# Attention phase: the rotated and transposed q and k reach the stacked operand tiles through double-buffered DRAM scratch instead of many SBUF-to-SBUF copies

A Trainium2 kernel in raw Bass, reviewed for correctness before it was run.

## The reference

~~~python
import numpy as np
import jax
import jax.numpy as jnp
def _softmax(x, axis=-1):
    return jax.nn.softmax(x, axis=axis)
def _gelu(x):
    return jax.nn.gelu(x, approximate=True)
def _silu(x):
    return jax.nn.silu(x)
def _sigmoid(x):
    return jax.nn.sigmoid(x)
def _layernorm(x, axis=-1, eps=1e-05):
    m = jnp.mean(x, axis=axis, keepdims=True)
    v = jnp.var(x, axis=axis, keepdims=True)
    return (x - m) / jnp.sqrt(v + eps)
def _scatter_add(tgt, idx, src, axis=0):
    return tgt.at[idx].add(src)
def _segment_sum(src, seg, n):
    return jax.ops.segment_sum(src, seg, n)
kernel_name = 'mk_flamingo_gated_d1_seqx_r4_c3582e'
def setup_inputs(seed: int=0):
    np.random.seed(seed)
    _w = jnp.asarray
    def _rec_inputs():
        import jax
        import jax.numpy as jnp
        _rk = jax.random.key(seed)
        x = 7.22e-05 + 1 * jax.random.normal(jax.random.fold_in(_rk, 1), (16, 256, 512), jnp.float32)
        _lenS = 256 - jax.random.randint(jax.random.fold_in(_rk, 7), (16,), 0, max(1, 256 // 4) + 1, jnp.int32)
        _lenS2 = 256 - jax.random.randint(jax.random.fold_in(_rk, 8), (16,), 0, max(1, 256 // 4) + 1, jnp.int32)
        _ctx_1024P = jax.random.normal(jax.random.fold_in(_rk, 11), (16, 16, 256), jnp.float32)
        _ctx_1024c = jax.random.dirichlet(jax.random.fold_in(_rk, 511), 0.3 * jnp.ones((16,), jnp.float32), (16, 256))
        _ctx_1024t = jnp.einsum('bsk,bkd->bsd', _ctx_1024c, _ctx_1024P)
        _ctx_1024t = _ctx_1024t * jax.lax.rsqrt(jnp.mean(jnp.square(_ctx_1024t)) + 1e-12) * 0.953939
        ctx_1024 = -1.39393e-06 + 0.999914 * (_ctx_1024t + 0.3 * jax.random.normal(jax.random.fold_in(_rk, 611), (16, 256, 256), jnp.float32))
        fside_BxSx2_0 = jax.random.uniform(jax.random.fold_in(_rk, 12), (16, 256, 2), jnp.float32, 0.0, 0.999707)
        _g = jax.random.normal(jax.random.fold_in(_rk, 9001), (2, 1), jnp.float32)
        _g = jnp.sign(_g) * jnp.maximum(jnp.abs(_g), 1.0) + (_g == 0) * 1.0
        g_xattn = _g[0]
        g_ffn = _g[1]
        return (x, ctx_1024, fside_BxSx2_0, g_xattn, g_ffn)
    x, ctx_1024, fside_BxSx2_0, g_xattn, g_ffn = _rec_inputs()
    def _L0_xattn_setup():
        import jax, jax.numpy as jnp
        import numpy as np
        DIM = 512
        CTX_DIM = 256
        N_HEADS = 32
        HEAD_DIM = DIM // N_HEADS
        POS_DIM = 2
        B, N, CTXN = (2, 512, 512)
        ROPE_BASE = 10000.0
        def apply_axial_rope(x, pos):
            b, n, h, d = x.shape
            p = pos.shape[-1]
            dpa = d // p
            half = dpa // 2
            freqs = ROPE_BASE ** (-jnp.arange(half, dtype=x.dtype) / half)
            ang = pos[..., :, None] * freqs
            cos = jnp.cos(ang)[:, :, None, :, :]
            sin = jnp.sin(ang)[:, :, None, :, :]
            xr = x.reshape(b, n, h, p, half, 2)
            x1, x2 = (xr[..., 0], xr[..., 1])
            out = jnp.stack([x1 * cos - x2 * sin, x1 * sin + x2 * cos], axis=-1)
            return out.reshape(b, n, h, d)
        key = jax.random.key(seed)
        ks = jax.random.split(key, 8)
        x = jax.random.normal(ks[0], (B, N, DIM), jnp.float32)
        ctx = jax.random.normal(ks[1], (B, CTXN, CTX_DIM), jnp.float32)
        pos_map = jax.random.uniform(ks[2], (B, N, POS_DIM), jnp.float32)
        ctx_pos_map = jax.random.uniform(ks[3], (B, CTXN, POS_DIM), jnp.float32)
        Wq = jax.random.normal(ks[4], (DIM, DIM), jnp.float32) / np.sqrt(DIM)
        Wkv = jax.random.normal(ks[5], (CTX_DIM, 2 * DIM), jnp.float32) / np.sqrt(CTX_DIM)
        Wout = jax.random.normal(ks[6], (DIM, DIM), jnp.float32) / np.sqrt(DIM)
        bout = jnp.zeros((DIM,), jnp.float32)
        return {'x': x, 'ctx': ctx, 'pos_map': pos_map, 'ctx_pos_map': ctx_pos_map, 'Wq': Wq, 'Wkv': Wkv, 'Wout': Wout, 'bout': bout}
    _L0_xattn_all = _L0_xattn_setup()
    _L0_xattn_in = {k: v for k, v in _L0_xattn_all.items() if k in ('Wq', 'Wkv', 'Wout', 'bout')}
    del _L0_xattn_all
    def _L0_ffn_setup():
        import jax, jax.numpy as jnp
        import numpy as np
        HID = 512
        INTER = 2048
        NEXP = 8
        TOPK = 2
        EPS = 1e-05
        def _mock_fused_moe(x, selected_experts, routing_weights, expert_weight):
            y = jnp.einsum('bsh,hd->bsd', x, expert_weight)
            scale = routing_weights.sum(axis=-1, keepdims=True)
            return y * scale
        key = jax.random.key(seed)
        ks = jax.random.split(key, 6)
        s = lambda fan_in: 1.0 / np.sqrt(fan_in)
        return {'hidden_states': jax.random.normal(ks[0], (4, 1024, HID), dtype=jnp.float32), 'gate_w': jax.random.uniform(ks[1], (HID, NEXP), jnp.float32, -s(HID), s(HID)), 'up_w': jax.random.uniform(ks[2], (HID, INTER), jnp.float32, -s(HID), s(HID)), 'down_w': jax.random.uniform(ks[3], (INTER, HID), jnp.float32, -s(INTER), s(INTER)), 'expert_weight': jax.random.normal(ks[4], (HID, HID), dtype=jnp.float32), 'ln_gamma': jnp.ones((HID,), jnp.float32), 'ln_beta': jnp.zeros((HID,), jnp.float32)}
    _L0_ffn_all = _L0_ffn_setup()
    _L0_ffn_in = {k: v for k, v in _L0_ffn_all.items() if k in ('gate_w', 'up_w', 'down_w', 'expert_weight', 'ln_gamma', 'ln_beta')}
    del _L0_ffn_all
    return {'x': x, 'ctx_1024': ctx_1024, 'fside_BxSx2_0': fside_BxSx2_0, 'g_xattn': g_xattn, 'g_ffn': g_ffn, 'L0_xattn_Wq': _L0_xattn_in['Wq'], 'L0_xattn_Wkv': _L0_xattn_in['Wkv'], 'L0_xattn_Wout': _L0_xattn_in['Wout'], 'L0_xattn_bout': _L0_xattn_in['bout'], 'L0_ffn_gate_w': _L0_ffn_in['gate_w'], 'L0_ffn_up_w': _L0_ffn_in['up_w'], 'L0_ffn_down_w': _L0_ffn_in['down_w'], 'L0_ffn_expert_weight': _L0_ffn_in['expert_weight'], 'L0_ffn_ln_gamma': _L0_ffn_in['ln_gamma'], 'L0_ffn_ln_beta': _L0_ffn_in['ln_beta']}
def reference(x, ctx_1024, fside_BxSx2_0, g_xattn, g_ffn, L0_xattn_Wq, L0_xattn_Wkv, L0_xattn_Wout, L0_xattn_bout, L0_ffn_gate_w, L0_ffn_up_w, L0_ffn_down_w, L0_ffn_expert_weight, L0_ffn_ln_gamma, L0_ffn_ln_beta):
    import jax
    import jax.numpy as jnp
    def _L0_xattn_ref(x, ctx, pos_map, ctx_pos_map, Wq, Wkv, Wout, bout):
        import jax, jax.numpy as jnp
        import numpy as np
        DIM = 512
        CTX_DIM = 256
        N_HEADS = 32
        HEAD_DIM = DIM // N_HEADS
        POS_DIM = 2
        B, N, CTXN = (2, 512, 512)
        ROPE_BASE = 10000.0
        def apply_axial_rope(x, pos):
            b, n, h, d = x.shape
            p = pos.shape[-1]
            dpa = d // p
            half = dpa // 2
            freqs = ROPE_BASE ** (-jnp.arange(half, dtype=x.dtype) / half)
            ang = pos[..., :, None] * freqs
            cos = jnp.cos(ang)[:, :, None, :, :]
            sin = jnp.sin(ang)[:, :, None, :, :]
            xr = x.reshape(b, n, h, p, half, 2)
            x1, x2 = (xr[..., 0], xr[..., 1])
            out = jnp.stack([x1 * cos - x2 * sin, x1 * sin + x2 * cos], axis=-1)
            return out.reshape(b, n, h, d)
        b, n, _ = x.shape
        ctx_n = ctx.shape[1]
        q = (x @ Wq).reshape(b, n, N_HEADS, HEAD_DIM)
        k, v = jnp.split(ctx @ Wkv, 2, axis=-1)
        k = k.reshape(b, ctx_n, N_HEADS, HEAD_DIM)
        v = v.reshape(b, ctx_n, N_HEADS, HEAD_DIM)
        q = apply_axial_rope(q, pos_map)
        k = apply_axial_rope(k, ctx_pos_map)
        scale = 1.0 / np.sqrt(HEAD_DIM).astype(np.float32)
        logits = jnp.einsum('bqhd,bkhd->bhqk', q, k) * scale
        w = jax.nn.softmax(logits, axis=-1)
        attn = jnp.einsum('bhqk,bkhd->bqhd', w, v)
        attn = attn.reshape(b, n, N_HEADS * HEAD_DIM)
        return attn @ Wout + bout
    def _L0_ffn_ref(hidden_states, gate_w, up_w, down_w, expert_weight, ln_gamma, ln_beta):
        import jax, jax.numpy as jnp
        import numpy as np
        HID = 512
        INTER = 2048
        NEXP = 8
        TOPK = 2
        EPS = 1e-05
        def _mock_fused_moe(x, selected_experts, routing_weights, expert_weight):
            y = jnp.einsum('bsh,hd->bsd', x, expert_weight)
            scale = routing_weights.sum(axis=-1, keepdims=True)
            return y * scale
        residuals = hidden_states
        logits = jnp.einsum('bsh,he->bse', hidden_states, gate_w)
        routing_weights, selected_experts = jax.lax.top_k(logits, TOPK)
        h = jnp.einsum('bsh,hi->bsi', residuals, up_w)
        h = jnp.square(jax.nn.relu(h))
        shared_out = jnp.einsum('bsi,ih->bsh', h, down_w)
        moe_out = _mock_fused_moe(hidden_states, selected_experts, routing_weights, expert_weight)
        y = shared_out + moe_out
        mu = y.mean(axis=-1, keepdims=True)
        var = jnp.mean(jnp.square(y - mu), axis=-1, keepdims=True)
        return (y - mu) * jax.lax.rsqrt(var + EPS) * ln_gamma + ln_beta
    x = x + jnp.tanh(g_xattn[0]) * _L0_xattn_ref(_layernorm(x, axis=-1), ctx_1024, fside_BxSx2_0, fside_BxSx2_0, L0_xattn_Wq, L0_xattn_Wkv, L0_xattn_Wout, L0_xattn_bout)
    x = x + jnp.tanh(g_ffn[0]) * _L0_ffn_ref(_layernorm(x, axis=-1), L0_ffn_gate_w, L0_ffn_up_w, L0_ffn_down_w, L0_ffn_expert_weight, L0_ffn_ln_gamma, L0_ffn_ln_beta)
    return x
_drawn_inputs = setup_inputs
def setup_inputs(seed=0):
    import zlib
    import numpy as np
    out = dict(_drawn_inputs(seed))
    spreads = {'L0_xattn_bout': (0.0, 0.1), 'L0_ffn_ln_gamma': (1.0, 0.2), 'L0_ffn_ln_beta': (0.0, 0.1)}
    factors = {'L0_ffn_up_w': 4.249, 'L0_ffn_down_w': 3.873}
    for name, (base, spread) in spreads.items():
        noise = np.random.default_rng([zlib.crc32(name.encode()), seed]).standard_normal(out[name].shape)
        drawn = base * np.exp(spread * noise) if base else spread * noise
        out[name] = jnp.asarray(drawn.astype(out[name].dtype))
    for name, factor in factors.items():
        out[name] = (out[name] * factor).astype(out[name].dtype)
    return out
~~~

## The kernel before

This version passed the check below.

Parts that the change does not touch are left out, as marked.

~~~python
from contextlib import ExitStack
import numpy as np
import concourse.bass as bass
from concourse import mybir
from concourse.alu_op_type import AluOpType as ALU
F32 = mybir.dt.float32
F32R = mybir.dt.float32r
ACT = mybir.ActivationFunctionType
AX = mybir.AxisListType
P = 128
B, S, D = 16, 256, 512
CD = 256
NH, HD = 32, 16
INTER, NEXP = 2048, 8
EPS = 1e-5
ROPE_BASE = 10000.0
POS = 2
HALF = HD // POS // 2
ANG = POS * HALF
TT = S // P
KC = D // P
CC = CD // P
NT = B * TT
STEPS = NH // 2
GROUPS = NH // 4
SCALE = 1.0 / float(np.sqrt(HD))
MC = INTER // P
BLK = 512
NB = B * S // BLK
UT = BLK // P
INC = 16
Q_PARTS = (0, 1, 0)
K_PARTS = (0, 0, 1)
ROWS_A = 3 * HD
ROWS_B = ROWS_A + 2
STACK_DMAS = 2 * len(Q_PARTS) * 8
PASSES = ((0, 0), (1, 0), (0, 1))
PREP_JOBS = ("X0", "Q0", "K0", "X1", "qT0", "Q1", "kT0", "K1", "qT1", "kT1")
PREP_SPLITS = ("X0", "X1", "qT0", "kT0", "qT1", "kT1")
ROPES = ("Q0", "K0", "Q1", "K1")
MID_JOBS = ("m0", "V0", "V1", "m1")
V_DONE = MID_JOBS.index("V1") + 1
TAIL_JOBS = ("a00", "a01", "aT0", "a10", "O0", "a11", "aT1", "O1")
SLOTS = {
    (0, 0): ["t:a00"], (0, 1): ["t:a01"], (1, 0): ["t:aT0"], (1, 1): ["t:a10", "n:m1"],
    (2, 0): ["p:X0"], (3, 0): ["t:O0"], (3, 1): ["p:Q0"], (4, 0): ["t:a11"], (4, 1): ["p:K0"],
    (5, 0): ["t:aT1"], (5, 1): ["p:X1"], (6, 0): ["p:qT0"], (6, 1): ["t:O1"], (7, 1): ["p:Q1"],
    (8, 0): ["p:kT0"], (9, 0): ["p:K1"], (9, 1): ["m:m0"], (10, 0): ["m:V0"], (10, 1): ["p:qT1"],
    (11, 0): ["p:kT1"], (12, 0): ["m:V1"],
}
for kind, jobs in (("p", PREP_JOBS), ("t", TAIL_JOBS), ("m", MID_JOBS[:-1]), ("n", MID_JOBS[-1:])):
    assert [x[2:] for at in sorted(SLOTS) for x in SLOTS[at] if x[0] == kind] == list(jobs), kind
def some(count):
    return not isinstance(count, int) or count > 0
def within(b):
    return not isinstance(b, int) or 0 <= b < B
def flamingo_gated(nc, x, ctxT, posT, g_x, g_f, wq, wkv, wout, bout, gate, up, down, wexp, gamma, beta, out):
    xt_d = x.rearrange("b (t p) d -> (b t) p d", p=P)
    out_d = out.rearrange("b (t p) d -> (b t) p d", p=P)
    ctx_d = ctxT.rearrange("b (c p) s -> b p c s", p=P)
    x1_d = nc.dram_tensor("x1_scratch", [NT, P, D], F32, kind="Internal").ap()
    with ExitStack() as stack:
        def sem(name):
            return stack.enter_context(nc.semaphore(name))
        def bank(name, shape):
            return stack.enter_context(nc.psum_tensor(name, shape, F32))
        pA = bank("pA", [P, 2, 512])
        pB = bank("pB", [P, 2, 512])
        pO = bank("pO", [P, 512])
        pP = bank("pP", [P, 512])
        pM = bank("pM", [P, 512])
        pT = bank("pT", [P, 512])
        acc = [pA[:, 0, :], pA[:, 1, :], pB[:, 0, :], pB[:, 1, :]]
        pU = [pO[:, :], pP[:, :]]
        pE = pM[:, :]
        pX = pT[:, :]
        def keep(name, shape, dt=F32):
            return stack.enter_context(nc.sbuf_tensor(name, shape, dt))
        ident = keep("ident", [P, P])
        g_att = keep("g_att", [P, 1])
        g_ffn = keep("g_ffn", [P, 1])
        neg_half = keep("neg_half", [P, 1])
        stats = keep("stats", [P, 6])
        meanvar = keep("meanvar", [P, 2])
        var_eps = keep("var_eps", [P, 1])
        rstd = keep("rstd", [P, 1])
        first = ExitStack()
        def sb1(name, shape, dt=F32):
            return first.enter_context(nc.sbuf_tensor(name, shape, dt))
        wq_s = [sb1(f"wq{i}", [P, KC, D], F32R) for i in range(2)]
        wk_s = [sb1(f"wk{i}", [P, CC, D], F32R) for i in range(2)]
        wv_s = [sb1(f"wv{i}", [P, CC, D], F32R) for i in range(2)]
        wo_s = [sb1(f"wo{i}", [P, KC, D], F32R) for i in range(2)]
        st_q = [sb1(f"stq{i}", [P, STEPS, S], F32R) for i in range(2)]
        st_k = [sb1(f"stk{i}", [P, STEPS, S], F32R) for i in range(2)]
        qT = [sb1(f"qT{i}", [P, KC, S], F32R) for i in range(2)]
        kT = [sb1(f"kT{i}", [P, KC, S], F32R) for i in range(2)]
        probs = sb1("probs", [P, 4, 2, TT, S])
        v_s = [sb1(f"v{i}", [P, TT, NH, HD + 1]) for i in range(2)]
        ctx_raw = sb1("ctx_raw", [P, CC, S])
        ctx_s = [[sb1(f"ctx{i}{j}", [P, CC, S], F32R) for j in range(2)] for i in range(2)]
# ... lines 102 to 124 left out
        def sb2(name, shape, dt=F32):
            return second.enter_context(nc.sbuf_tensor(name, shape, dt))
# ... lines 127 to 134 left out
        fx = sb2("fx", [P, D])
        fres = sb2("fres", [P, D])
        y_s = sb2("y_s", [P, UT, D])
        g_gamma = sb2("g_gamma", [P, D])
        g_beta = sb2("g_beta", [P, D])
        gl = sb2("gl", [NEXP, BLK])
        glT = sb2("glT", [P, UT, NEXP])
        top = sb2("top", [P, UT, 8])
        route = [sb2(f"route{i}", [P, UT]) for i in range(2)]
        second.close()
        ident_made = sem("ident_made")
        consts_made = sem("consts_made")
        k_ones = sem("k_ones")
        o_zeroed = sem("o_zeroed")
        passed = sem("passed")
        small_in = sem("small_in")
        w_raw = [sem(f"w_raw{k}") for k in range(4)]
        w_hi = sem("w_hi")
        w_lo = sem("w_lo")
        gates_made = sem("gates_made")
        bias_made = sem("bias_made")
        setup = sem("setup")
        trig = sem("trig")
        tables = sem("tables")
        x_in = [sem(f"x_in{t}") for t in range(2)]
        ctx_in = sem("ctx_in")
        ctx_split = sem("ctx_split")
        st_made = sem("st_made")
        mv_made = sem("mv_made")
        ve_made = sem("ve_made")
        rstd_made = sem("rstd_made")
        xn_made = sem("xn_made")
        p_done = sem("p_done")
        p_taken = sem("p_taken")
        p_hi = sem("p_hi")
        roped = sem("roped")
        st_in = [sem(f"st_in{h}") for h in range(2)]
        a_done = sem("a_done")
        max_done = sem("max_done")
        m_done = sem("m_done")
        m_taken = sem("m_taken")
        m_hi = sem("m_hi")
        m_in = sem("m_in")
        b_done = sem("b_done")
        exp_done = sem("exp_done")
        av_done = sem("av_done")
        av_taken = sem("av_taken")
        t_done = sem("t_done")
        t_taken = sem("t_taken")
        t_hi = sem("t_hi")
        rd_made = sem("rd_made")
        res_in = [sem(f"res_in{t}") for t in range(2)]
        res_made = sem("res_made")
        x1_made = sem("x1_made")
        x1_out = [sem(f"x1_out{t}") for t in range(2)]
        f_small = sem("f_small")
        gb_made = sem("gb_made")
        gt_hi = sem("gt_hi")
        gt_lo = sem("gt_lo")
        fx_in = sem("fx_in")
        fxn_made = sem("fxn_made")
        x_done = sem("x_done")
        x_taken = sem("x_taken")
        x_hi = sem("x_hi")
        top_made = sem("top_made")
        route_made = sem("route_made")
        u_done = sem("u_done")
        relu_made = sem("relu_made")
        hid_hi = sem("hid_hi")
        sq_made = sem("sq_made")
        hid_lo = sem("hid_lo")
        d_done = sem("d_done")
        e_done = sem("e_done")
# ... lines 208 to 221 left out
        for c in range(KC):
            chunks.append((wout[c * P:(c + 1) * P, :], wo_s, c))
        W1 = len(chunks)
        up_d = up.rearrange("(c p) n -> p c n", p=P)
        ffn_chunks = []
# ... lines 227 to 234 left out
        def ffn_chunk(key):
            kind, m = key
            if kind == "up":
                return up_d[:, :, m * P:(m + 1) * P], [w[:, :, m * P:(m + 1) * P] for w in up_s]
            if kind == "dn":
                return down[m * P:(m + 1) * P, :], [w[:, m, :] for w in dn_s]
            return wexp[m * P:(m + 1) * P, :], [w[:, m, :] for w in ex_s]
        def raw2(k, key):
            r = y_s[:, k % 4, :]
            return r.rearrange("p (c n) -> p c n", c=KC) if key[0] == "up" else r
        def alone(eng):
            eng.sem_inc(passed, 1)
        block = stack.enter_context(nc.Block())
        def phase1(eng, iteration, prologue):
            for i in prologue:
                iteration(i, i)
            with eng.Fori(0, (B - 4) // 2) as trip:
                iteration(2 * trip + 2, 0)
                iteration(2 * trip + 3, 1)
            for i in range(B - 2, B + 1):
                iteration(i, i)
        PRO = (-2, -1, 0, 1)
        @block.sync
        def _(sp):
            sp.dma_start(g_att[:], g_x.partition_broadcast(P)).then_inc(small_in, INC)
            sp.dma_start(g_ffn[:], g_f.partition_broadcast(P)).then_inc(small_in, INC)
            sp.dma_start(gbout[:], bout.partition_broadcast(P)).then_inc(small_in, INC)
            sp.dma_start(pos_s, posT).then_inc(small_in, INC)
            for k, (src, _, _) in enumerate(chunks):
                if k >= 4:
                    sp.wait_ge(w_lo, k - 3)
                sp.dma_start(raw1[k % 4], src).then_inc(w_raw[k % 4], INC)
            def load_x(b, par):
                for t in range(TT):
                    n = b * TT + t
                    if some(n - 1):
                        sp.wait_ge(xn_made, n - 1)
                    alone(sp)
                    sp.dma_start(xin[t][:], xt_d[n]).then_inc(x_in[t], INC)
                if some(b):
                    sp.wait_ge(ctx_split, 2 * b)
                alone(sp)
                sp.dma_start(ctx_raw[:], ctx_d[b]).then_inc(ctx_in, INC)
            def load_stacks(b, par, half):
                sp.wait_ge(p_taken, len(PREP_JOBS) * (b + 1))
                alone(sp)
                if some((b - 2) * STEPS + 8 * (half + 1)):
                    sp.wait_ge(b_done, (b - 2) * STEPS + 8 * (half + 1))
                for dst, src, parts in ((st_q[par], qT, Q_PARTS), (st_k[par], kT, K_PARTS)):
                    for r, part in enumerate(parts):
                        for j in range(8):
                            row = 64 * (j % 2) + HD * r
                            slot = 8 * half + j // 2
                            sp.dma_start(
                                dst[row:row + HD, slot:slot + 5:4, :].bitcast(F32),
                                src[part][HD * j:HD * (j + 1), 2 * half:2 * half + 2, :].bitcast(F32),
                            ).then_inc(st_in[half], INC)
            def load_max(b, par, half):
                sp.wait_ge(m_taken, len(MID_JOBS) * b + MID_JOBS.index(f"m{half}") + 1)
                for part in range(2):
                    for q in range(2):
                        row = 64 * q + ROWS_A + part
                        sp.dma_start(st_q[par][row:row + 1, 8 * half:8 * half + 8, :].bitcast(F32),
                                     mT[part][q:NH // 2:2, :].bitcast(F32)).then_inc(m_in, INC)
            def iteration(i, par):
                b2, b1, bt = i + 2, i + 1, i - 1
                if within(b1):
                    load_stacks(b1, (par + 1) % 2, 1)
                if within(b2) and not (isinstance(i, int) and i == -2):
                    load_x(b2, par % 2)
                if within(bt):
                    for t in range(TT):
                        n = bt * TT + t
                        if some(bt):
                            sp.wait_ge(x1_out[t], INC * bt)
                        alone(sp)
                        sp.dma_start(xres[t][:], xt_d[n]).then_inc(res_in[t], INC)
                if within(i):
                    load_max(i, par % 2, 1)
                if within(bt):
                    for t in range(TT):
                        n = bt * TT + t
                        sp.wait_ge(x1_made, n + 1)
                        alone(sp)
                        sp.dma_start(x1_d[n], xres[t][:]).then_inc(x1_out[t], INC)
                if within(b1):
                    load_max(b1, (par + 1) % 2, 0)
                if within(b2):
                    load_stacks(b2, par % 2, 0)
            load_x(0, 0)
            sp.wait_ge(k_ones, 1)
            phase1(sp, iteration, PRO)
            for t in range(TT):
                sp.wait_ge(x1_out[t], INC * B)
            sp.dma_start(g_gamma[:], gamma.partition_broadcast(P)).then_inc(f_small, INC)
            sp.dma_start(g_beta[:], beta.partition_broadcast(P)).then_inc(f_small, INC)
            sp.dma_start(gt_raw[:], gate.rearrange("(c p) e -> p c e", p=P)).then_inc(f_small, INC)
            def load_fx(n):
                if some(n):
                    sp.wait_ge(x_done, x_job(n - 1) + 1)
                alone(sp)
                sp.dma_start(fx[:], x1_d[n]).then_inc(fx_in, INC)
            def x_job(n):
                return (UT + 2) * (n // UT) + n % UT
            def load_w(key):
                k = chunk_no[key]
                sp.wait_ge(w_lo, k - 3)
                sp.dma_start(raw2(k, key), ffn_chunk(key)[0]).then_inc(w_raw[k % 4], INC)
            for n in range(UT):
                load_fx(n)
            for key in w_early:
                load_w(key)
            def next_fx(j, u):
                sp.wait_ge(x_done, (UT + 2) * (j + 1) + u if u else (UT + 2) * j + UT)
                alone(sp)
                sp.dma_start(fx[:], x1_d[(j + 1) * UT + u]).then_inc(fx_in, INC)
            def fblock(j, first_block=False, last=False):
                if not first_block:
                    for u in range(UT):
                        n = (j - 1) * UT + u
                        sp.dma_start(fres[:], x1_d[n]).then_inc(fres_in, INC)
                        sp.wait_ge(out_made, n + 1)
                        alone(sp)
                        sp.dma_start(out_d[n], y_s[:, u, :]).then_inc(out_out[u], INC)
                if first_block:
# ... lines 360 to 376 left out
        def _(pool):
            nc.gpsimd.memset(ident[:], 0.0).then_inc(ident_made, 1)
            nc.gpsimd.memset(neg_half[:], -0.5)
            for i in range(2):
                last = nc.gpsimd.memset(v_s[i][:, :, :, HD:HD + 1], 1.0)
            last.then_inc(consts_made, 1)
            pool.wait_ge(ident_made, 1)
            nc.gpsimd.affine_select(out=ident[:], in_=ident[:], compare_op=ALU.not_equal, fill=1.0, base=0,
                                    pattern=[[-1, P]], channel_multiplier=1).then_inc(ident_made, 1)
            def inv_std(count):
                pool.wait_ge(mv_made, count)
                if some(count - 1):
                    pool.wait_ge(rstd_made, count - 1)
                alone(pool)
                nc.gpsimd.tensor_scalar_add(var_eps[:], meanvar[:, 1:2], EPS).then_inc(ve_made, 1)
                pool.wait_ge(ve_made, count)
                nc.gpsimd.tensor_tensor(rstd[:], var_eps[:], neg_half[:], ALU.pow).then_inc(rstd_made, 1)
            def rope_sum(b, name):
                r = ROPES.index(name)
                pool.wait_ge(p_taken, len(PREP_JOBS) * b + PREP_JOBS.index(name) + 1)
                t1 = rot[name[0]]
                nc.gpsimd.tensor_tensor(t1[:], t1[:], rot2[:], ALU.add).then_inc(roped, 1)
            def iteration(i, par):
                b2, bt = i + 2, i - 1
                if within(b2):
                    inv_std(b2 * TT + 1)
                    pool.wait_ge(ctx_in, INC * (b2 + 1))
                    hi, lo = ctx_s[par % 2]
                    if some(b2 - 1):
                        pool.wait_ge(m_done, len(MID_JOBS) * (b2 - 2) + V_DONE)
                    alone(pool)
                    nc.gpsimd.tensor_copy(hi[:], ctx_raw[:]).then_inc(ctx_split, 1)
                    pool.wait_ge(ctx_split, 2 * b2 + 1)
                    nc.gpsimd.tensor_tensor(lo[:], ctx_raw[:], hi[:].bitcast(F32), ALU.subtract).then_inc(ctx_split, 1)
                if within(bt):
                    if isinstance(i, int) and bt == 0:
                        pool.wait_ge(bias_made, 1)
                    for t in range(TT):
                        pool.wait_ge(res_in[t], INC * (bt + 1))
                        nc.gpsimd.tensor_tensor(xres[t][:], xres[t][:], gbout[:], ALU.add).then_inc(res_made, 1)
                if within(b2):
                    inv_std(b2 * TT + 2)
                    for name in ROPES:
                        rope_sum(b2, name)
            phase1(pool, iteration, PRO)
            def ffn_inv_std(count):
# ... lines 423 to 438 left out
                if not first_block:
                    for u in range(UT):
                        finish_y(j - 1, u, done + u + 1)
                if not last:
                    for u in range(UT):
                        ffn_inv_std(done + UT + u + 1)
            fblock(0, first_block=True)
            with pool.Fori(0, (NB - 2) // 2) as trip:
                fblock(2 * trip + 1)
                fblock(2 * trip + 2)
            fblock(NB - 1, last=True)
            for u in range(UT):
                finish_y(NB - 1, u, 2 * UT * NB - UT + u + 1)
        @block.scalar
        def _(act):
            act.wait_ge(setup, 8)
            nc.scalar.activation(sin_a, ang.rearrange("p n a j -> p n (a j)"), ACT.Sin).then_inc(trig, 1)
            nc.scalar.activation(cos_a, turns.rearrange("p n a j -> p n (a j)"), ACT.Sin).then_inc(trig, 1)
            act.wait_ge(small_in, INC * 4)
            nc.scalar.activation(g_att[:], g_att[:], ACT.Tanh).then_inc(gates_made, 1)
            nc.scalar.activation(g_ffn[:], g_ffn[:], ACT.Tanh).then_inc(gates_made, 1)
            for k, (_, dst, c) in enumerate(chunks):
                act.wait_ge(w_raw[k % 4], INC * (k // 4 + 1))
                nc.scalar.copy(dst[0][:, c, :], raw1[k % 4]).then_inc(w_hi, 1)
            def job(kind, name, i, par):
                if kind == "p":
                    b, par = i + 2, par % 2
                    if not within(b) or name not in PREP_SPLITS:
                        return
                    act.wait_ge(p_done, len(PREP_JOBS) * b + PREP_JOBS.index(name) + 1)
                    psum = pP[:, :].rearrange("p (c s) -> p c s", c=KC)
                    t = int(name[-1])
                    if name[0] == "X":
                        nc.scalar.copy(xnT[0][:], psum).then_inc(p_hi, 1)
                        return
                    if some(b):
                        for half in range(2):
                            act.wait_ge(st_in[half], INC * STACK_DMAS * b)
                    if name[0] == "q":
                        nc.scalar.mul(qT[0][:, :, t * P:(t + 1) * P], psum, SCALE).then_inc(p_hi, 1)
                    else:
                        nc.scalar.copy(kT[0][:, :, t * P:(t + 1) * P], psum).then_inc(p_hi, 1)
                elif kind in "mn":
                    b = i + 1 if kind == "m" else i
                    par = (par + 1) % 2 if kind == "m" else par % 2
                    if not within(b):
                        return
                    act.wait_ge(m_done, len(MID_JOBS) * b + MID_JOBS.index(name) + 1)
                    k = int(name[-1])
                    if name[0] == "V":
                        if some(b - 1):
                            act.wait_ge(av_done, GROUPS * (b - 1))
                        nc.scalar.copy(v_s[par][:, k, :, 0:HD],
                                       pM[:, :].rearrange("p (h e) -> p h e", h=NH)).then_inc(m_taken, 1)
                    else:
                        if some(2 * b + k):
                            act.wait_ge(m_in, 4 * INC * (2 * b + k))
                        nc.scalar.copy(mT[0][:], pM[0:NH // 2, 0:S]).then_inc(m_hi, 1)
                else:
                    b = i - 1
                    if not within(b) or name[:2] != "aT":
                        return
                    act.wait_ge(t_done, len(TAIL_JOBS) * b + TAIL_JOBS.index(name) + 1)
                    nc.scalar.copy(aT[0][:], pT[:, :].rearrange("p (c s) -> p c s", c=KC)).then_inc(t_hi, 1)
            def take_av(b, g):
                act.wait_ge(av_done, GROUPS * b + g + 1)
                need = len(TAIL_JOBS) * (b - 1) + (4 if g < GROUPS // 2 else 6)
                if some(need):
                    act.wait_ge(t_done, need)
                nc.scalar.copy(av_s[:, g, :], pO[:, 0:S]).then_inc(av_taken, 1)
            def iteration(i, par):
                for s in range(STEPS):
                    for item in SLOTS.get((s, 0), []):
                        job(item[0], item[2:], i, par)
                    if within(i):
                        if s >= 2 and s % 2 == 0:
                            take_av(i, s // 2 - 1)
                        act.wait_ge(b_done, STEPS * i + s + 1)
                        if some(GROUPS * i + s // 2 - 1):
                            act.wait_ge(av_done, GROUPS * i + s // 2 - 1)
                        nc.scalar.activation(probs[:, s % 4, :, :, :].rearrange("p a b s -> p a (b s)"),
                                             pB[:, :, :], ACT.Exp).then_inc(exp_done, 1)
                    for item in SLOTS.get((s, 1), []):
                        job(item[0], item[2:], i, par)
                if within(i):
                    take_av(i, GROUPS - 1)
            phase1(act, iteration, PRO)
            for t in range(TT):
                act.wait_ge(x1_out[t], INC * B)
            act.wait_ge(f_small, 3 * INC)
            nc.scalar.copy(gt_s[0][:], gt_raw[:]).then_inc(gt_hi, 1)
            def split(key):
                k = chunk_no[key]
                act.wait_ge(w_raw[k % 4], INC * (k // 4 + 1))
                nc.scalar.copy(ffn_chunk(key)[1][0], raw2(k, key)).then_inc(w_hi, 1)
            def turned(j, par, u):
                act.wait_ge(x_done, (UT + 2) * j + u + 1)
                nc.scalar.copy(fT[par][0][:, :, u * P:(u + 1) * P],
                               pX.rearrange("p (c s) -> p c s", c=KC)).then_inc(x_hi, 1)
            def fblock(j, par, first_block=False, last=False):
                for m in range(MC):
                    a = MC * j + m
                    act.wait_ge(u_done, a + 1)
                    if some(a - 1):
                        act.wait_ge(hid_lo, a - 1)
                    nc.scalar.activation(relu[m % 2][:], pU[m % 2], ACT.Relu).then_inc(relu_made, 1)
                    act.wait_ge(relu_made, a + 1)
                    if some(a - 1):
                        act.wait_ge(d_done, a - 1)
                    nc.scalar.activation(hid[m % 2][0][:], relu[m % 2][:], ACT.Square).then_inc(hid_hi, 1)
                    if m == 1:
                        act.wait_ge(x_done, (UT + 2) * j + UT + 1)
                        nc.scalar.copy(gl[:], pX[0:NEXP, :]).then_inc(x_taken, 1)
                    if not last and m in X_AT:
# ... lines 553 to 559 left out
            def expert_out(j, par, u):
                act.wait_ge(e_done, UT * j + u + 1)
                act.wait_ge(route_made, j + 1)
                if isinstance(j, int) and j == 0:
                    act.wait_ge(w_lo, W1 + len(ffn_chunks))
                else:
                    act.wait_ge(out_out[u], INC * j)
                nc.scalar.activation(y_s[:, u, :], pE, ACT.Copy,
                                     scale=route[par % 2][:, u:u + 1]).then_inc(e_taken, 1)
# ... lines 569 to 572 left out
            fblock(0, 0, first_block=True)
            with act.Fori(0, (NB - 2) // 2) as trip:
                fblock(2 * trip + 1, 1)
                fblock(2 * trip + 2, 0)
            fblock(NB - 1, 1, last=True)
        @block.tensor
        def _(pe):
# ... lines 580 to 582 left out
            pe.wait_ge(w_lo, W1)
            def product(dst, lhs, rhs, chunks_):
                n = 0
                for c in range(chunks_):
                    for a, w in PASSES:
                        last = nc.tensor.matmul(dst, lhs(a, c), rhs(w, c), start=(n == 0),
                                                stop=(n == 3 * chunks_ - 1))
                        n += 1
                return last
            def turn(dst, src):
                for c in range(KC):
                    last = nc.tensor.transpose(dst[:, c * P:(c + 1) * P], src(c), ident[:])
                return last
            def job(kind, name, i, par):
                if kind == "p":
                    b, par = i + 2, par % 2
                    if not within(b):
                        return
                    pos = PREP_JOBS.index(name)
                    if some(len(PREP_JOBS) * b + pos):
                        pe.wait_ge(p_taken, len(PREP_JOBS) * b + pos)
                    t = int(name[-1])
                    if name[0] == "X":
# ... lines 606 to 613 left out
                    else:
                        src = rot[name[0].upper()]
                        pe.wait_ge(roped, len(ROPES) * b + ROPES.index(name[0].upper() + name[-1]) + 1)
                        last = turn(pP, lambda c: src[:, c * P:(c + 1) * P])
                    last.then_inc(p_done, 1)
                elif kind in "mn":
                    b = i + 1 if kind == "m" else i
                    par = (par + 1) % 2 if kind == "m" else par % 2
                    if not within(b):
                        return
                    pos = MID_JOBS.index(name)
                    k = int(name[-1])
                    if some(len(MID_JOBS) * b + pos):
                        pe.wait_ge(m_taken, len(MID_JOBS) * b + pos)
                    if name[0] == "V":
                        last = product(pM[:, :], lambda a, c: ctx_s[par][a][:, c, k * P:(k + 1) * P],
# ... lines 630 to 636 left out
                else:
# ... lines 638 to 640 left out
                    pos = TAIL_JOBS.index(name)
                    if some(len(TAIL_JOBS) * b + pos):
                        pe.wait_ge(t_taken, len(TAIL_JOBS) * b + pos)
                    if name[:2] == "aT":
                        last = turn(pT, lambda c: attn[:, c * P:(c + 1) * P])
                    elif name[0] == "O":
                        last = product(pT[:, :], lambda a, c: aT[a][:, c, :], lambda w, c: wo_s[w][:, c, :], KC)
                    else:
                        t, half = int(name[1]), int(name[2])
                        pe.wait_ge(av_taken, GROUPS * b + GROUPS // 2 * (half + 1))
                        last = turn(pT, lambda c: av_s[:, GROUPS // 2 * half + c, t * P:(t + 1) * P])
                    last.then_inc(t_done, 1)
            def logits_a(b, par, s):
                if s % 8 == 0:
                    pe.wait_ge(st_in[s // 8], INC * STACK_DMAS * (b + 1))
                if some(STEPS * b + s):
                    pe.wait_ge(max_done, STEPS * b + s)
                for t in range(TT):
                    for q in range(2):
                        rows = slice(64 * q, 64 * q + ROWS_A)
                        last = nc.tensor.matmul(pA[:, q, t * S:(t + 1) * S], st_q[par][rows, s, t * P:(t + 1) * P],
                                                st_k[par][rows, s, :], start=True, stop=True)
                last.then_inc(a_done, 1)
            def logits_b(b, par, s):
                if s % 8 == 0:
                    pe.wait_ge(m_in, 4 * INC * (2 * b + s // 8 + 1))
                if some(STEPS * b + s):
                    pe.wait_ge(exp_done, STEPS * b + s)
                for t in range(TT):
                    for q in range(2):
                        rows = slice(64 * q, 64 * q + ROWS_B)
                        last = nc.tensor.matmul(pB[:, q, t * S:(t + 1) * S], st_k[par][rows, s, t * P:(t + 1) * P],
                                                st_q[par][rows, s, :], start=True, stop=True)
                last.then_inc(b_done, 1)
            def times_v(b, par, g):
                pe.wait_ge(exp_done, STEPS * b + 2 * g + 2)
                if g == 0:
                    pe.wait_ge(m_taken, len(MID_JOBS) * b + V_DONE)
                if some(GROUPS * b + g):
                    pe.wait_ge(av_taken, GROUPS * b + g)
                for t in range(TT):
                    for j in range(4):
                        last = nc.tensor.matmul(pO[32 * j:32 * j + HD + 1, 0:S], v_s[par][:, t, 4 * g + j, :],
                                                probs[:, (2 * g + j // 2) % 4, j % 2, t, :],
                                                start=(t == 0), stop=(t == TT - 1))
# ... lines 686 to 701 left out
            def turned(j, u):
                n = UT * j + u
                pe.wait_ge(fxn_made, n + 1)
                if some((UT + 2) * j + u):
                    pe.wait_ge(x_taken, (UT + 2) * j + u)
                turn(pX, lambda c: fx[:, c * P:(c + 1) * P]).then_inc(x_done, 1)
# ... lines 708 to 770 left out
        def _(dve):
# ... lines 772 to 788 left out
            for k, part in enumerate((hi_pi, two_pi - hi_pi)):
                dve.wait_ge(setup, 3 + k)
                nc.vector.scalar_tensor_tensor(ang, turns, -part, ang, ALU.mult, ALU.add).then_inc(setup, 1)
            dve.wait_ge(setup, 5)
            pi = float(np.float32(3.1415925))
# ... lines 794 to 809 left out
            dve.wait_ge(tables, 1)
            def mean_var(src, count):
                if some(count - 1):
                    dve.wait_ge(mv_made, count - 1)
                nc.vector.bn_stats(stats[:], src).then_inc(st_made, 1)
                dve.wait_ge(st_made, count)
                if some(count - 1):
                    dve.wait_ge(rstd_made, count - 1)
                alone(dve)
                nc.vector.bn_aggr(meanvar[:], stats[:]).then_inc(mv_made, 1)
            def normalise(dst, src, count):
                dve.wait_ge(rstd_made, count)
                return nc.vector.tensor_scalar(dst, src, meanvar[:, 0:1], rstd[:, 0:1], ALU.subtract, ALU.mult)
            def job(kind, name, i, par):
                if kind == "p":
                    b = i + 2
# ... lines 826 to 829 left out
                    if name in PREP_SPLITS:
                        dve.wait_ge(p_hi, len(PREP_SPLITS) * b + PREP_SPLITS.index(name) + 1)
                        psum = pP[:, :].rearrange("p (c s) -> p c s", c=KC)
                        if name[0] == "X":
                            op = nc.vector.tensor_tensor(xnT[1][:], psum, xnT[0][:].bitcast(F32), ALU.subtract)
                        else:
                            src, scale = (qT, SCALE) if name[0] == "q" else (kT, 1.0)
                            cut = slice(t * P, (t + 1) * P)
                            op = nc.vector.scalar_tensor_tensor(src[1][:, :, cut], psum, scale,
                                                                src[0][:, :, cut].bitcast(F32),
                                                                ALU.mult, ALU.subtract)
                        op.then_inc(p_taken, 1)
                        return
                    dve.wait_ge(p_done, len(PREP_JOBS) * b + pos + 1)
                    n = TT * b + t
                    xv = pP[:, :].rearrange("p (h k two) -> p h k two", h=NH, two=2)
# ... lines 846 to 851 left out
                    if some(len(ROPES) * b + r):
                        dve.wait_ge(roped, len(ROPES) * b + r)
                    nc.vector.tensor_tensor(view(rot2), xv[:, :, :, ::-1], table(sin_t), ALU.mult).then_inc(p_taken, 1)
                elif kind in "mn":
                    b = i + 1 if kind == "m" else i
# ... lines 857 to 861 left out
                else:
# ... lines 863 to 867 left out
                    if name[:2] == "aT":
# ... lines 869 to 871 left out
                        return
                    dve.wait_ge(t_done, len(TAIL_JOBS) * b + pos + 1)
                    if name[0] == "O":
                        n = TT * b + t
# ... lines 876 to 883 left out
                    c = 4 * b + 2 * t + half
                    nc.vector.reciprocal(rden[:], heads[:, :, HD]).then_inc(rd_made, 1)
                    dve.wait_ge(rd_made, c + 1)
                    nc.vector.tensor_tensor(
# ... lines 888 to 993 left out
X_AT = (5, 7, 9, 11)
E_AT = (12, 13, 14, 15)
def kernel(**inputs):
# ... lines 997 to 1019 left out
    args = [nc.dram_tensor(k, v.shape, mybir.dt.from_np(v.dtype), kind="ExternalInput").ap()
            for k, v in arrays.items()]
    out = nc.dram_tensor("out", (B, S, D), F32, kind="ExternalOutput").ap()
# ... lines 1023 to 1026 left out
~~~

## The change

The stacked q and k operands were assembled by 48 small SBUF-to-SBUF DMAs per half batch. The new code writes the high and low parts of `qT` and `kT` to a DRAM scratch pair per batch parity with four DMAs. It then gathers each half of the stacks with twelve larger DMAs through a head-wise view of that scratch. A new semaphore `turned_out` orders stores before loads, and it also lets the scalar engine refill `qT` and `kT` as soon as the stores have landed.

~~~diff
--- before.py
+++ after.py
@@ -32,9 +32,9 @@
 Q_PARTS = (0, 1, 0)
 K_PARTS = (0, 0, 1)
 ROWS_A = 3 * HD
 ROWS_B = ROWS_A + 2
-STACK_DMAS = 2 * len(Q_PARTS) * 8
+STACK_DMAS = 2 * len(Q_PARTS) * 2
 PASSES = ((0, 0), (1, 0), (0, 1))
 PREP_JOBS = ("X0", "Q0", "K0", "X1", "qT0", "Q1", "kT0", "K1", "qT1", "kT1")
 PREP_SPLITS = ("X0", "X1", "qT0", "kT0", "qT1", "kT1")
 ROPES = ("Q0", "K0", "Q1", "K1")
@@ -57,8 +57,10 @@
 def flamingo_gated(nc, x, ctxT, posT, g_x, g_f, wq, wkv, wout, bout, gate, up, down, wexp, gamma, beta, out):
     xt_d = x.rearrange("b (t p) d -> (b t) p d", p=P)
     out_d = out.rearrange("b (t p) d -> (b t) p d", p=P)
     ctx_d = ctxT.rearrange("b (c p) s -> b p c s", p=P)
+    qk_d = [[[nc.dram_tensor(f"{x}T_{'hl'[part]}_{par}", [D, S], F32, kind="Internal").ap() for part in range(2)]
+             for x in "qk"] for par in range(2)]
     x1_d = nc.dram_tensor("x1_scratch", [NT, P, D], F32, kind="Internal").ap()
     with ExitStack() as stack:
         def sem(name):
             return stack.enter_context(nc.semaphore(name))
@@ -167,8 +169,9 @@
         p_done = sem("p_done")
         p_taken = sem("p_taken")
         p_hi = sem("p_hi")
         roped = sem("roped")
+        turned_out = sem("turned_out")
         st_in = [sem(f"st_in{h}") for h in range(2)]
         a_done = sem("a_done")
         max_done = sem("max_done")
         m_done = sem("m_done")
@@ -274,22 +277,31 @@
                 if some(b):
                     sp.wait_ge(ctx_split, 2 * b)
                 alone(sp)
                 sp.dma_start(ctx_raw[:], ctx_d[b]).then_inc(ctx_in, INC)
+            def store_turned(b, par):
+                sp.wait_ge(p_taken, len(PREP_JOBS) * (b + 1))
+                alone(sp)
+                if some(b - 1):
+                    for half in range(2):
+                        sp.wait_ge(st_in[half], INC * STACK_DMAS * (b - 1))
+                        alone(sp)
+                for dst, src in zip(qk_d[par], (qT, kT)):
+                    for part in range(2):
+                        sp.dma_start(dst[part].rearrange("(c p) s -> p c s", p=P),
+                                     src[part][:].bitcast(F32)).then_inc(turned_out, INC)
             def load_stacks(b, par, half):
-                sp.wait_ge(p_taken, len(PREP_JOBS) * (b + 1))
+                sp.wait_ge(turned_out, 4 * INC * (b + 1))
                 alone(sp)
                 if some((b - 2) * STEPS + 8 * (half + 1)):
                     sp.wait_ge(b_done, (b - 2) * STEPS + 8 * (half + 1))
-                for dst, src, parts in ((st_q[par], qT, Q_PARTS), (st_k[par], kT, K_PARTS)):
+                for dst, src, parts in ((st_q[par], qk_d[par][0], Q_PARTS), (st_k[par], qk_d[par][1], K_PARTS)):
                     for r, part in enumerate(parts):
-                        for j in range(8):
-                            row = 64 * (j % 2) + HD * r
-                            slot = 8 * half + j // 2
-                            sp.dma_start(
-                                dst[row:row + HD, slot:slot + 5:4, :].bitcast(F32),
-                                src[part][HD * j:HD * (j + 1), 2 * half:2 * half + 2, :].bitcast(F32),
-                            ).then_inc(st_in[half], INC)
+                        heads = src[part].rearrange("(l q d) s -> q d l s", q=2, d=HD)
+                        for q in range(2):
+                            row = 64 * q + HD * r
+                            sp.dma_start(dst[row:row + HD, 8 * half:8 * half + 8, :].bitcast(F32),
+                                         heads[q, :, 8 * half:8 * half + 8, :]).then_inc(st_in[half], INC)
             def load_max(b, par, half):
                 sp.wait_ge(m_taken, len(MID_JOBS) * b + MID_JOBS.index(f"m{half}") + 1)
                 for part in range(2):
                     for q in range(2):
@@ -319,8 +331,9 @@
                         sp.dma_start(x1_d[n], xres[t][:]).then_inc(x1_out[t], INC)
                 if within(b1):
                     load_max(b1, (par + 1) % 2, 0)
                 if within(b2):
+                    store_turned(b2, par % 2)
                     load_stacks(b2, par % 2, 0)
             load_x(0, 0)
             sp.wait_ge(k_ones, 1)
             phase1(sp, iteration, PRO)
@@ -471,10 +484,9 @@
                     if name[0] == "X":
                         nc.scalar.copy(xnT[0][:], psum).then_inc(p_hi, 1)
                         return
                     if some(b):
-                        for half in range(2):
-                            act.wait_ge(st_in[half], INC * STACK_DMAS * b)
+                        act.wait_ge(turned_out, 4 * INC * b)
                     if name[0] == "q":
                         nc.scalar.mul(qT[0][:, :, t * P:(t + 1) * P], psum, SCALE).then_inc(p_hi, 1)
                     else:
                         nc.scalar.copy(kT[0][:, :, t * P:(t + 1) * P], psum).then_inc(p_hi, 1)
~~~

## The check

The check is the build for the chip, then a run in the instruction-level simulator with its race detector on. The run must end, and the outputs must be finite and agree with the reference within bounds. The ways it can end:

A. it passes
B. a data race: two accesses to the same memory (SBUF, PSUM or DRAM) that nothing orders, a PSUM bank conflict among them
C. a semaphore race: a wait that different increments can meet, or an increment or clear that is not ordered with a wait and can change what the wait sees
D. deadlock or hang: instructions wait on each other for ever, whether the build finds the cycle, the simulator stops, or the run times out
E. NaN or inf turns up in an output or on the way
F. wrong values: finite, but they differ from the reference by more than the check allows
G. a read of memory that was never written or still holds another tile's data, or an access out of bounds
H. the build refuses the kernel: no space, an operand or instruction that the hardware rules do not allow, or a check of the builder such as low-precision accumulation
I. the chip stops the program with an error

## The review, before the run

**Index mapping.** The old copy put channel `128c + 16j + d` at slot `4c + j//2` and row `64*(j%2) + 16r + d`. With head `h = 8c + j`, that is slot `h//2` and half `h%2`. The store `"(c p) s -> p c s"` keeps channel `128c + p`. The load `"(l q d) s -> q d l s"` with `q=2, d=16` reads channel `32l + 16q + d`, so `l = h//2` and `q = h%2`. Both sides of the load are `[16, 8, 256]`, and both sides of the store are `[128, 4, 256]`. The mapping is the same, and all 512 scratch rows are written before any is read.

**Counts.** `STACK_DMAS = 2*3*2 = 12` matches two stacks, three parts and two values of `q`. Each batch therefore adds 192 to each `st_in[half]`. The stores are 2×2 = 4 DMAs, or 64 per batch, matching `4 * INC * (b + 1)`.

**DRAM read after write.** `load_stacks` waits for `turned_out` at 64(b+1) on the issuing engine. At that moment exactly 4(b+1) stores have been issued, so no later store can fill the count. A completion wait is what the Trainium skill page "DMA: Bandwidth & Descriptors" requires between dependent DMAs.

**DRAM write after read.** Batches b and b-2 share `qk_d[par]`. `store_turned(b)` waits for both `st_in[half]` at 192(b-1), which covers batches 0 to b-2. `some(b - 1)` skips batches 0 and 1, where the scratch is fresh.

**Refilling qT and kT.** The scalar engine waits for `turned_out` at 64b before writing part 0. The vector engine writes part 1 only after `p_hi`. The store of b itself waits for `p_taken` at 10(b+1), so act's wait cannot be met early by a later store.

**Least trusted place: `st_in`.** The old act wait on `st_in` forced batch b-1's stack loads to finish before batch b's could be issued. That wait is gone. `store_turned(b)` now waits for 192(b-1) while up to 192b has been issued, so increments of batch b-1 could in principle stand in for missing ones of b-2.

What closes it is PE order. Batch b-1's loads need all ten of its `p_taken`, including `kT1` at slot (11,0) of iteration b-3.
- In that iteration, `m0` of batch b-2 sits at (9,1) and needs `logits_a(b-2, 0..7)`.
- `m1` of b-2 sits at (1,1) of the next iteration and needs steps up to 15.
- With one `logits_a` per step, `logits_a(b-2, 8)` comes no later than step 10, before `kT1`.

PE has therefore passed both waits `pe.wait_ge(st_in[s // 8], ...)` for b-2 before b-1's loads can start. The same chain keeps PE's own wait for b from being met by increments of b+1. The PE iteration body is not shown, so one `logits_a` per step is inferred from the slots.

**Stack reuse.** The `b_done` waits are unchanged, and each half still covers its own eight slots. Rows 0–47 and 64–111 do not meet the max rows written by `load_max`.

**Deadlock.** `store_turned(b2)` stands where `load_stacks(b2, 0)` already waited for `p_taken`. Its extra waits concern older batches only. Act's new wait needs only batch b-1's stores, issued one sync iteration earlier. In the prologue, i=-2 stores batch 0 and i=-1 loads its second half.

**Phase change.** Sync has observed all stores before the final loads. The FFN tiles reuse that memory only after `x1_out`, which follows through PE.

**Build and numerics.** `x` in the comprehension does not leak. The scratch names are distinct. Both DMA sides are F32 by bitcast, so there is no cast on the sync queue, and the bits are copied unchanged. SBUF use is unchanged and one semaphore is added.

Chances: A 83%, B 4%, C 5%, D 2%, E 0.5%, F 1.5%, G 1%, H 2.5%, I 0.5%.

Forecast: A

## The result

The version passed the check.

## Which parts matter

Each of these was run through the same check:

- the change without its part at lines 283 to 291 (from `for dst, src, parts in ((st_q[par], qT, Q_PARTS), (st_k[par], kT, K_PA`) of the kernel before: failed with a semaphore race ("SemaphoreRace: PE (I-3660) waits for semaphore $131 st_in0 >= 192, which can be met by SP (I-91) (incremented it to 16), SP (I-92) (incremented it to 32), SP (I-93) (incremented it to 48), SP (I-94) (incremented it to 64), SP (I-95) (incremented it to 80), SP (I-96) (incremented it to 96), SP (I-97) (incremented it to 112), SP (I-98) (incremented it to 128), SP (I-99) (incremented it to 144), SP (I-100) (incremented it to 160), SP (I-101) (incremented it to 176), SP (I-102) (incremented it to 192) and also by SP (I-93) (incremented it to 48), SP (I-94) (")
- the change without its part at lines 323 to 476 (from `load_stacks(b2, par % 2, 0)`) of the kernel before: deadlocked ("DeadlockException: Deadlock detected! / simulate(): machine quiescent with 31 timeline(s) still parked — deadlock: /   core 0 I-1592: parked on SemWait { wait: SyncWait { sync_type: semaphore, id: 126, ant_name: Some("p_done"), wait_mode: sem_ge_imm, wait_value: Some(11), wait_reg: None }, receive_overhead_ns: 8 }")

## Why

**Counts of `st_in`.** `STACK_DMAS = 2 * len(Q_PARTS) * 2` is 12. The new loop issues two stacks × three parts × two values of `q`, which is 12 DMAs and 192 per half and batch. PE waits for `INC * STACK_DMAS * (b + 1)`, so batch 0 passes only at the full total.

The run with the old load loop kept decides this. That loop issues 2×3×8 = 48 DMAs per half against a wait of 192, so different sets of increments can meet it. The tool said so: "PE (I-3660) waits for semaphore $131 st_in0 >= 192, which can be met by SP (I-91) (incremented it to 16)" and "also by SP (I-93) (incremented it to 48)".

**Store before load.** `sp.wait_ge(turned_out, 4 * INC * (b + 1))` follows four stores per batch on the same queue. Half 0 is loaded right after `store_turned(b2, par % 2)`. Half 1 is loaded first in the next iteration, before the next store. Exactly 4(b+1) stores have been issued both times, so the wait needs every one of them.

**The store call and act's wait, left out together.** `load_stacks(0, 0, 0)` is SP's last step in iteration -2. It then waits for `turned_out` at 64, and nothing increments that semaphore. `load_x(1, ...)` comes later, in SP's iteration -1, so it is never issued.

Act's X0 job of batch 1, at slot (2,0) of iteration -1, waits for `p_done` at 10·1 + 0 + 1 = 11. Of the jobs shown, it is the one that waits for that value. PE's X0 lines are left out; act copies their result to `xnT[0]`, so they should need the normalised x of batch 1, hence SP's load. The report "parked on SemWait" with `wait_value: Some(11)` on `p_done` fits. The root is the missing increment; the parked `p_done` wait is downstream of it.

**Refilling `qT` and `kT`.** Act waits for `turned_out` at 64b before it writes part 0. The vector engine writes part 1 after `p_hi`. The store of batch b waits for `p_taken` at 10(b+1), which comes after both writes, so it cannot supply the count early.

**Scratch reuse.** Batches b and b-2 share `qk_d[par]`. `sp.wait_ge(st_in[half], INC * STACK_DMAS * (b - 1))` covers the loads of batches 0 to b-2. Increments of batch b-1 do not stand in for them, because PE has already waited for b-2's stacks before `kT1` of b-1 completes `p_taken`.

**Layout.** Channel `32l + 16q + d` goes to slot `l` and row `64q + 16r + d`, which is where the old copies put it. The passing outputs agree with it.

**Not settled.** No run drops act's `turned_out` wait alone, nor the two `st_in` waits in `store_turned`; both are not run. That PE runs `logits_a(b-2, 8)` before `kT1` of b-1 is inferred from `SLOTS`, since those PE lines are left out. The pass agrees with it but does not isolate it.

## On a chip

The check shows nothing of speed: the path now goes through DRAM, and the Trainium skill page "DMA: Bandwidth & Descriptors" gives a fixed cost of about 2 µs per DMA, mostly the write receipt, heaviest for HBM. The same page names the full completion count as the ordering to use between dependent DMAs, and the code waits for full counts on both sides of the scratch; before a store overwrites the scratch, that the count is full rests on the PE order inferred above. No run on a chip is shown.

## The review in hindsight

The forecast of A was right. The deciding step was counting increments against waits per batch: 12 DMAs to 192, and four stores to 64 with "exactly 4(b+1) stores" issued at each wait. The first run with a part left out shows that a load loop which issues more DMAs than this count ends in a semaphore race.

The review also saw that dropping act's `st_in` wait removed an order that used to separate consecutive batches' stack loads. It looked for a replacement through PE instead of assuming one. It said openly that one `logits_a` per step was inferred, and the pass agrees with that inference.

There is no real flaw. The deadlock section weighed the extra waits and noted that the prologue stores batch 0. It did not say that the first `load_stacks` hangs if the store call is missing, but the call is present, so nothing turned on it.

## What to carry to other kernels

When several small DMAs are merged into fewer, recount the constant that every wait on their semaphore is built from. A run here that kept the old 48 DMAs against a wait sized for 12 failed as a semaphore race. When a copy is split into a store and a load through DRAM, check that the store is really called before the first load waits for it, and that the load waits for the full count of every store issued so far. A reported parked wait may lie several engines downstream of the increment that never came.
